# A change to a kernel

A Trainium2 kernel in raw Bass. Each change is traced through the code before it is run; then its result is given, and at the end why.

## The inputs

The reference program's inputs, by name, type and shape:

~~~text
L0_attn_x: float32 [16, 256, 128]
L0_attn_W_in: float32 [128, 256]
L0_attn_conv_x_w: float32 [4, 1, 128]
L0_attn_conv_x_b: float32 [128]
L0_attn_conv_z_w: float32 [4, 1, 128]
L0_attn_conv_z_b: float32 [128]
L0_attn_W_xdbl: float32 [128, 96]
L0_attn_W_dt: float32 [64, 128]
L0_attn_inv_dt: float32 [128]
L0_attn_D: float32 [128]
L0_attn_W_out: float32 [256, 128]
L0_attn_b_out: float32 [128]
L0_ffn_Wqkv: float32 [6, 128, 3072]
L0_ffn_q_scale: float32 [6, 64]
L0_ffn_k_scale: float32 [6, 64]
L0_ffn_Wo: float32 [6, 1024, 128]
L0_ffn_ln_g: float32 [6, 128]
L0_ffn_ln_b: float32 [6, 128]
L0_ffn_W1: float32 [6, 128, 682]
L0_ffn_b1: float32 [6, 682]
L0_ffn_W2: float32 [6, 341, 128]
L0_ffn_b2: float32 [6, 128]
~~~

## The kernel

This version passes the check below. Parts that the changes do not touch are left out, as marked.

~~~python
from contextlib import ExitStack
import numpy as np
import concourse.bass as bass
from concourse import mybir
ALU = mybir.AluOpType
ACT = mybir.ActivationFunctionType
AX_X = mybir.AxisListType.X
F32 = mybir.dt.float32
F32R = mybir.dt.float32r
P = 128
BATCH, SEQ, DIM = 16, 256, 128
TOKENS = BATCH * SEQ
GB = 2
GT = GB * SEQ
GROUPS = TOKENS // GT
TILES = TOKENS // P
DEPTH, HEADS, DH, WINDOW = 6, 16, 64, 32
INNER = HEADS * DH
PAIRS = HEADS // 2
FF = int(DIM * 4 * 2 / 3)
FCH = [(0, 128), (128, 128), (256, FF - 256)]
D_STATE, DT_RANK, D_CONV = 16, 64, 4
# ... lines 23 to 27 left out
UW = 2 * P + WINDOW
# ... lines 29 to 33 left out
AHEAD = 2
STATE_PE = {1: (0, 1), 2: (2, 3, 4), 5: (5,), 7: (6, 7), 9: ('xdbl',), 12: ('dt',)}
# ... lines 36 to 45 stand in the diff
QUADS = PAIRS // 2
KSLOT = 2
# ... lines 48 to 50 left out
CHUNKS = 8
# ... lines 52 to 67 left out
BACK = {"load": 10, "silu": 5, "mul": 8, "transpose": 9, "add": 9, "store": 12}
# ... lines 69 to 118 left out
def build(nc, x_in, W_in, W_xdbl, W_dt, W_out, mvec, Wqkv, Wo, W1, W2, lvec, tabs_c, mask_c, ident_c,
          headsum_c, conv_w, out):
    ctx = ExitStack()
    with ctx:
        def sb(name, shape, dt=F32):
            return ctx.enter_context(nc.sbuf_tensor(name, shape, dt))
        def seqs(ap):
            return ap.rearrange("p (b t) -> p b t", b=GB)
        def sem(name):
            return ctx.enter_context(nc.semaphore(name))
        xT = sb("xT", [P, TOKENS])
        rot = sb("rot", [P, 2 * PAIRS, GT])
        wide = sb("wide", [P, PAIRS, GT])
        sq = sb("sq", [P, NSQ, GT])
        vtok = sb("vtok", [P, 4, INNER])
        wqk_h = sb("wqk_h", [P, NBLK, P], F32R)
        wqk_l = sb("wqk_l", [P, NBLK, P], F32R)
        wv_h = sb("wv_h", [P, INNER], F32R)
        wv_l = sb("wv_l", [P, INNER], F32R)
        w1_h = sb("w1_h", [P, 2 * FF], F32R)
        w1_l = sb("w1_l", [P, 2 * FF], F32R)
# ... lines 140 to 142 left out
        xh = sb("xh", [P, 2, GB, SEQ], F32R)
        xl = sb("xl", [P, 2, GB, SEQ], F32R)
        ab = sb("ab", [P, 2, 2, GT])
        swp = sb("swp", [P, 2, GT])
        sm = sb("sm", [P, 2, 2, UW])
        pr = sb("pr", [P, 4, 2, 2, P + WINDOW])
        pt = sb("pt", [P, 4, 2, 2, P + WINDOW])
        xs2 = sb("xs2", [P, GT])
        rkb = sb("rkb", [P, KSLOT, GT])
        rkb_r = rkb[:, :, :].bitcast(F32R)
        xn_h = sb("xn_h", [P, GT], F32R)
        xn_l = sb("xn_l", [P, GT], F32R)
        gg = sb("gg", [P, 3, GT])
        xs = sb("xs", [P, GT])[:, :]
        xv, xn = gg[:, 0, :], gg[:, 1, :]
        tab = sb("tab", [P, 4, SEQ])
        ltab = sb("ltab", [P, 4, SEQ])
# ... lines 160 to 164 left out
        rsum = sb("rsum", [P, GT])
# ... lines 166 to 177 left out
        bank = [ctx.enter_context(nc.psum_tensor(f"bank{i}", [P, GT], F32)) for i in range(8)]
        k_dram = nc.dram_tensor("k_scratch", (2, 2, 4, GT), F32, kind="Internal").ap()
        c_dram = nc.dram_tensor("c_scratch", (2, D_STATE, GT), F32, kind="Internal").ap()
        s_dram = nc.dram_tensor("s_scratch", (P, TOKENS), F32, kind="Internal").ap()
        wide_f = wide[:, :, :].rearrange("p a n -> p (a n)")
        mx = bank[1][:, UW:UW + 4].rearrange("p (t i) -> p t i", t=2)
        pt_f, pr_f = (t[:, :, :, :, :].rearrange("p a b c d -> p (a b c d)") for t in (pt, pr))
# ... lines 185 to 191 stand in the diff
        w_in = ab[:, 0, 0, 0:2 * P]
        w_xdbl = ab[:, 0, 1, 0:DT_RANK + 2 * D_STATE]
        w_dt = ab[:, 1, 0, 0:P]
        w_out = ab[:, 1, 1, 0:2 * P]
        taps_c = ltab[:, :, :]
        w_conv = sm[:, :, :, :].rearrange("p a b c -> p (a b c)")[:, 0:D_CONV * 2 * P].rearrange("p (k n) -> p k n", k=D_CONV)
        cC = [rot[:, i, :] for i in range(4)] + [sq[:, 4 + i, :] for i in range(4)]
        u, z_act, delta, du = ([rot[:, i, :], rot[:, i + 1, :]] for i in (4, 6, 9, 11))
        xd, yy = rot[:, 8, :], rot[:, 13, :]
# ... lines 201 to 204 left out
        x_back = [raw[:, 0, :], raw[:, 1, :], ab[:, 0, 0, :], ab[:, 0, 1, :], ab[:, 1, 0, :], ab[:, 1, 1, :],
# ... lines 206 to 213 left out
        ln0_xT = sem("ln0_xT")
        conv_made, consts_made = sem("conv_made"), sem("consts_made")
        m_conv, m_silu, m_xdbl, m_xd = (sem(f"m_{n}") for n in ("conv", "silu", "xdbl", "xd"))
        m_dt, m_soft, m_soft2, m_softl, m_delta, m_B = (
            sem(f"m_{n}") for n in ("dt", "soft", "soft2", "softl", "delta", "B"))
        c_kept, c_in = sem("c_kept"), [sem(f"c_in_{r}") for r in range(NC)]
        m_dA, m_dBu, m_scan, m_hC, m_acc, m_y, m_s, m_sout, m_sdma = (
# ... lines 221 to 227 left out
        x_hi, x_split = sem("x_hi"), sem("x_split")
        swap_in = [sem(f"swap_in_{r}") for r in range(2)]
        qk_proj, qk_sq, qk_mul, qk_rot = sem("qk_proj"), sem("qk_sq"), sem("qk_mul"), sem("qk_rot")
# ... lines 231 to 239 left out
        xs_in, xs2_in = sem("xs_in"), sem("xs2_in")
        f_cen, f_xc, f_sq, f_var, f_ln, f_rstd, f_xn, f_gb, f_hi, f_split = (
            sem(f"f_{n}") for n in ("cen", "xc", "sq", "var", "ln", "rstd", "xn", "gb", "hi", "split"))
# ... lines 243 to 246 left out
        credited = [x_hi, x_split, qk_proj, qk_sq, qk_mul, qk_rot, sq_part, sq_clamp,
# ... lines 248 to 304 left out
        def chunk_views(c):
            if c in QK_CHUNKS:
                a = QK_CHUNKS.index(c)
                return (raw[:, c % 2, :].rearrange("p (r n) -> p r n", r=2), qk_chunk(wqk_h, a), qk_chunk(wqk_l, a))
            if c in V_CHUNKS:
                cols = slice(WC * V_CHUNKS.index(c), WC * V_CHUNKS.index(c) + WC)
                return raw[:, c % 2, :], wv_h[:, cols], wv_l[:, cols]
            cols = slice(FF * (c - 6), FF * (c - 6) + FF)
            return raw[:, c % 2, 0:FF], w1_h[:, cols], w1_l[:, cols]
        @block.sync
        def _(sp_e):
# ... lines 316 to 319 left out
            for dst, src in ((w_in, W_in),
                             (taps_c, conv_w[:, :].to_broadcast([P, D_CONV * 2 * P]).rearrange("p (k n) -> p k n", k=D_CONV)),
                             (ident[:, :], ident_c), (mv[:, :], mvec), (w_xdbl, W_xdbl), (w_dt[0:DT_RANK, :], W_dt)):
                sp_e.dma_start(dst, src).then_inc(consts_in, 16)
            load_x(1)
            for dst, src in ((w_out[:, :].rearrange("p (t c) -> p t c", t=2), W_out.rearrange("(t p) c -> p t c", p=P)),
                             (lv_all[:, :], lvec), (tab[:, :, :], tabs_c), (mask[:, :], mask_c),
                             (headsum[:, :, :], headsum_c)):
                sp_e.dma_start(dst, src).then_inc(later_in, 16)
            for g in range(2, GROUPS):
                load_x(g)
            def load_chunk(layer, c):
                done = layer * CHUNKS + c - 1
                if done > 0:
                    sp_e.wait_ge(w_lo, done)
                if c in QK_CHUNKS:
                    a = QK_CHUNKS.index(c)
                    for r in range(2):
                        cols = slice(INNER * r + 2 * P * a, INNER * r + 2 * P * a + 2 * P)
                        sp_e.dma_start(raw[:, c % 2, 2 * P * r:2 * P * r + 2 * P],
                                       Wqkv[bass.ds(layer, 1), :, cols].rearrange("l p n -> p (l n)"))\
                            .then_inc(raw_in[c % 2], 16)
                elif c in V_CHUNKS:
                    c0 = 2 * INNER + WC * V_CHUNKS.index(c)
                    sp_e.dma_start(raw[:, c % 2, :], Wqkv[bass.ds(layer, 1), :, c0:c0 + WC].rearrange("l p n -> p (l n)"))\
                        .then_inc(raw_in[c % 2], 16)
                else:
                    c0 = FF * (c - 6)
                    sp_e.dma_start(raw[:, c % 2, 0:FF], W1[bass.ds(layer, 1), :, c0:c0 + FF].rearrange("l p n -> p (l n)"))\
                        .then_inc(raw_in[c % 2], 16)
            def load_wo(layer):
                sp_e.dma_start(wo[:, :, :], Wo[bass.ds(layer, 1), :, :].rearrange("l (t p) c -> p (l t) c", p=P))\
                    .then_inc(wo_in, 16)
            def load_w2(layer):
                sp_e.dma_start(w2[:, 0:2, :], W2[bass.ds(layer, 1), 0:256, :].rearrange("l (t p) c -> p (l t) c", p=P))\
# ... lines 355 to 360 stand in the diff
                sp_e.dma_start(c_dram[g % 2, :, :], xd[DT_RANK + D_STATE:DT_RANK + 2 * D_STATE, :]).then_inc(c_kept, 16)
            def spread_C(n, g):
                if n == 0:
                    sp_e.wait_ge(c_kept, 16 * g + 16)
                after(sp_e, m_w, g, D_STATE, n + 1 - NC)
                sp_e.dma_start(cC[n % NC], c_dram[g % 2, n:n + 1, :].to_broadcast([P, GT])).then_inc(c_in[n % NC], 16)
            def store_s(g):
                sp_e.wait_ge(m_sout, g + 1)
                sp_e.dma_start(s_dram[:, g * GT:g * GT + GT], s_out).then_inc(m_sdma, 16)
            for c in range(2):
                load_chunk(0, c)
# ... lines 372 to 374 left out
            for g in range(GROUPS):
                for n in range(D_STATE):
# ... lines 377 to 391 stand in the diff
                    sp_e.dma_start(x_back[g].rearrange("p (t c) -> p t c", c=DIM), xv[:, 4 * g:4 * g + 4, :]).then_inc(s_in, 16)
                    sp_e.dma_start(sq[:, g, :], s_dram[:, g * GT:g * GT + GT]).then_inc(s_in, 16)
            def store(g):
                ov = out.rearrange("b (t p) c -> p (b t) c", p=P)
                sp_e.wait_ge(g_out, g + 1 + CREDIT)
# ... lines 397 to 402 stand in the diff
                    made = (n16 + (16 * q + j + 1))
                    sp_e.wait_ge(qk_mul, made)
                    for r in range(2):
                        sp_e.dma_start(swp[r:P:2, j % 2, :], ab[1 - r:P:2, j % 2, 1, :]).then_inc(swap_in[j % 2], 16)
# ... lines 407 to 414 left out
                def spread_k_norm(p, q):
# ... lines 416 to 421 left out
                    for i in range(2):
                        sp_e.dma_start(rkb[64 * i:64 * i + 64, p % KSLOT, :],
                                       k_dram[h, r, 2 * m + i:2 * m + i + 1, :].to_broadcast([64, GT]))\
                            .then_inc(kb_in[p % KSLOT], 16)
                def shift(q):
                    added = (n.n[1] + (q + 1))
                    src = seqs(xT[:, bass.ds(gs[1] * GT, GT)])
                    sp_e.wait_ge(at_add, added)
# ... lines 430 to 442 stand in the diff
                        shift_next(gs[2])
# ... lines 444 to 447 left out
                    if s == AT["k_out"][0] and nxt is not None:
                        keep_k_norms(0, nxt)
                    if s in SPREAD_STEPS and group_of(SPREAD_STEPS[s][0], o) is not None:
                        spread_k_norm(SPREAD_STEPS[s][1], group_of(SPREAD_STEPS[s][0], o))
                    if s in LOAD_AT.get(kind, ()):
                        load_chunk(nl, LOAD_AT[kind][s])
                    if kind == "last" and s == BACK["load"]:
                        load_back()
                    if kind == "drain" and s == BACK["store"]:
                        for g in range(GROUPS - 1):
                            store(g)
# ... lines 459 to 465 left out
            store(GROUPS - 1)
            sp_e.wait_ge(out_dma, 16 * GROUPS)
        @block.tensor
        def _(pe):
            def turn_x(g):
                after(pe, m_soft, g - 1, 1, 0)
                after(pe, m_rl, g - 1, 1, 0)
                if g > 0:
                    pe.wait_ge(ln0_xT, g)
                pe.wait_ge(ln0_xn, 4 * g + 4)
                for t in range(4):
                    mm = pe.transpose(bank[3][:, t * P:t * P + P], xtok[g][:, t, :], ident[:, :])
                mm.then_inc(ln0_tr, 1)
            def prelude(part, g, par):
                if isinstance(part, int):
                    src = seqs(xT[:, bass.ds(g * GT, GT)])
                    i, piece = part // 4, part % 4
                    k, lo, hi = ((1, 0, SEQ), (0, 1, SEQ), (2, 0, SEQ - 1), (3, 0, SEQ - 2))[piece]
                    if part == 0:
                        pe.wait_ge(ln0_xT, g + 1)
                    if piece == 0:
                        after(pe, m_silu, g, 2, i - 1)
                    mm = pe.matmul(seqs(bank[i][:, :])[:, :, lo:hi], w_conv[:, k, i * P:i * P + P],
                                   src[:, :, lo + k - 1:hi + k - 1], start=(piece == 0), stop=(piece == 3),
# ... lines 490 to 492 left out
                if part == "xdbl":
# ... lines 494 to 496 left out
                    pe.matmul(bank[2][0:96, :], w_xdbl, u[par], start=True, stop=True).then_inc(m_xdbl, 1)
                if part == "dt":
# ... lines 499 to 501 left out
                    pe.wait_ge(ln0_xT, min(g + 2, GROUPS))
                    pe.matmul(bank[3][:, :], w_dt[0:DT_RANK, :], xd[0:DT_RANK, :], start=True, stop=True)\
                        .then_inc(m_dt, 1)
            def spread_B(n, g, par):
                if n == 0:
                    after(pe, m_xsplit, g, 1, 1)
                after(pe, m_scan, g, D_STATE, n - 2)
                grown = bank[4 + (g * D_STATE + n) % 3][:, :]
                pe.matmul(grown, pick_B[n], xd_h[par], start=True, stop=False)
                pe.matmul(grown, pick_B[n], xd_l[par], start=False, stop=True).then_inc(m_B, 1)
            def add_pair(k, g):
                after(pe, m_w, g, D_STATE, 2 * k + 2)
                if k not in SINGLE:
                    after(pe, m_hC, g, SUMS, summed(k + 1))
                if k == 0:
                    after(pe, m_y, g, 1, 0)
                parts = (2 * k, 2 * k + 1) if k in SINGLE else (2 * k + 1,)
                for n in parts:
                    mm = pe.matmul(bank[7][:, :], ident[:, :], hC[n % 4], start=(n in (0, 1) and n == parts[0]),
                                   stop=(n == D_STATE - 1))
                mm.then_inc(m_acc, 1)
            def state_out(g, par, more=True):
                after(pe, m_y, g, 1, 1)
                after(pe, m_xsplit, g, 1, 2 if more else 1)
                pe.matmul(bank[2][:, :], w_out[:, 0:P], yy, start=True, stop=False)
                pe.matmul(bank[2][:, :], w_out[:, P:2 * P], z_act[par], start=False, stop=True).then_inc(m_s, 1)
            def group(g, par, more):
# ... lines 529 to 533 left out
                for n in range(D_STATE):
                    if n + 2 < D_STATE:
                        spread_B(n + 2, g, par)
                    elif more:
                        spread_B(n + 2 - D_STATE, following, 1 - par)
                    if n >= 4 and n % 2 == 0:
                        add_pair(n // 2 - 2, g)
                    elif n in (0, 2) and g > 0:
                        add_pair(n // 2 + 6, before)
                    if n == STATE_AT["out"] and g > 0:
                        state_out(before, 1 - par)
# ... lines 545 to 555 left out
            for part in ("xdbl", "dt"):
                prelude(part, 0, 0)
# ... lines 558 to 567 stand in the diff
                pe.wait_ge(g_out, g - 1 + CREDIT)
                for t in range(4):
                    mm = pe.transpose(bank[g % 2][:, t * P:t * P + P], sq[:, g, t * P:t * P + P], ident[:, :])
# ... lines 571 to 579 stand in the diff
                              "var": (f_ln, n1, 1), "g": (f_gelu, n3, 3), "a": (f_h, n3, 3), "dn": (f_add, n1, 1)}
                    before = dict(zip(ROLES, (-3 if prev2 is not None else None, prev2, prev, cur)))
# ... lines 582 to 594 left out
                def project(j, q, bk):
                    if j == 0:
                        pe.wait_ge(x_split, n1 + (q + 1))
# ... lines 598 to 600 left out
                    three_pass(pe, bk[:, :], wqk_h[:, blk, :], wqk_l[:, blk, :],
                               xh[:, 1 - par, :, :].rearrange("p b t -> p (b t)"),
                               xl[:, 1 - par, :, :].rearrange("p b t -> p (b t)")).then_inc(qk_proj, 1)
                def make_v(s):
# ... lines 605 to 616 left out
                    for t in range(2):
                        mm = three_pass(pe, bank[3][:, t * VW:t * VW + VW], xh[:, xb, b, t * P:t * P + P],
                                        xl[:, xb, b, t * P:t * P + P], wv_h[:, cols], wv_l[:, cols])
                    mm.then_inc(v_proj, 1)
                def square_sums(k, q):
                    pe.wait_ge(qk_sq, n16 + (16 * q + 4 * k + 4))
                    for t in range(4):
                        mm = pe.matmul(bank[7][32 * t:32 * t + 32, :], headsum[:, k % 2, :],
# ... lines 625 to 650 left out
                def outputs(s, p, q):
# ... lines 652 to 656 left out
                    for b in range(2):
                        e = 2 * p + b
                        c0 = b * SEQ
                        for t in range(2):
                            cols = slice(c0, c0 + P + WINDOW) if t == 0 else slice(c0 + P, c0 + SEQ)
                            for i in range(2):
                                ch = slice((2 * p + i) * DH, (2 * p + i) * DH + DH)
                                mm = pe.matmul(bank[3][64 * i:64 * i + 64, cols], vtok[:, 2 * b + t, ch],
                                               pt[:, e % 4, i, t, 0:cols.stop - cols.start],
# ... lines 666 to 681 left out
                def up(half, c, q, bk):
                    if half == 1 and c == 0:
# ... lines 684 to 687 left out
                    cols = slice(half * FF + c0, half * FF + c0 + cn)
                    three_pass(pe, bk[0:cn, :], w1_h[:, cols], w1_l[:, cols], xn_h[:, :], xn_l[:, :]).then_inc((f_a, f_g)[half], 1)
                def down(c, q):
                    cn = FCH[c][1]
                    if c == 0 and kind == "first":
# ... lines 693 to 697 left out
                def bank_work(s, whats):
                    k = sum(len(step) for step in BANK_STEPS[:s])
                    for b, (role, what, i, _) in enumerate(BANK_STEPS[s]):
# ... lines 701 to 713 left out
                        elif what in ("g", "a"):
                            up(("a", "g").index(what), i, q, bk)
                        elif what == "dn":
                            down(0, q)
# ... lines 718 to 723 stand in the diff
                    for role, c in due("down", s):
                        if c > 0 and group_of(role, o) is not None:
# ... lines 726 to 745 left out
            pe.wait_ge(w_lo, EARLY)
# ... lines 747 to 749 left out
        def _(act):
# ... lines 751 to 767 left out
            def x_store(g):
                act.wait_ge(ln0_tr, g + 1)
                act.activation(xT[:, g * GT:g * GT + GT], bank[3][:, :], ACT.Copy).then_inc(ln0_xT, 1)
            act.preload_act_table_set("natural_log_exp_and_others")
# ... lines 772 to 779 left out
            def prelude(part, g, par):
                if part == "silu":
                    after(act, m_y, g, 1, -1)
                    after(act, m_s, g, 1, -1)
                    for i, o in enumerate((u[par], z_act[par])):
                        after(act, m_conv, g, 2, i + 1)
                        act.activation(o, bank[i][:, :], ACT.Silu, bias=mv[:, M_CXB + i:M_CXB + i + 1]).then_inc(m_silu, 1)
                    act.preload_act_table_set("natural_log_exp_and_others")
                if part == "xd":
# ... lines 789 to 791 left out
                    act.activation(xd[0:96, :], bank[2][0:96, :], ACT.Copy).then_inc(m_xd, 1)
                    act.activation(xd_h[par], bank[2][0:96, :], ACT.Copy).then_inc(m_xh, 1)
                if part == "soft":
                    after(act, m_dt, g, 1, 1)
                    after(act, m_delta, g, 1, 0)
                    act.activation(sp[0], bank[3][:, :], ACT.Abs, bias=mv[:, M_DT2:M_DT2 + 1]).then_inc(m_soft, 1)
# ... lines 798 to 801 left out
            def state_out(g):
                after(act, m_s, g, 1, 1)
                after(act, m_sdma, g, 16, 0)
                act.activation(s_out, bank[2][:, :], ACT.Identity, bias=mv[:, M_BO:M_BO + 1]).then_inc(m_sout, 1)
            def decay(n, g, par):
                if n == 0:
                    after(act, m_delta, g, 1, 1)
                after(act, m_scan, g, D_STATE, n - 3)
                act.activation(seqs(dA[n % 4])[:, :, 1:SEQ], seqs(delta[par])[:, :, 1:SEQ], ACT.Exp,
                               scale=-float(n + 1)).then_inc(m_dA, 1)
            def split_high(layer, c):
                total = 112 if c % 2 == 0 else 80
                due = {0: 32, 2: 64, 4: 96, 6: 112, 1: 32, 3: 48, 5: 64, 7: 80}[c]
                landed = total * layer + due
                act.wait_ge(raw_in[c % 2], landed)
                src, hi, _ = chunk_views(c)
                act.activation(hi, src, ACT.Copy).then_inc(w_hi, 1)
            def group(g, par, more):
                before = g - 1
                following = g + 1
                for n in range(D_STATE):
                    if n + AHEAD < D_STATE:
                        decay(n + AHEAD, g, par)
                    elif more:
# ... lines 826 to 831 stand in the diff
                        if n == LN_AT["rstd"]:
                            x_rstd(g + 2)
                        if n in (LN_AT["normal"], LN_AT["normal"] + 1):
                            x_normal(g + 2, ((0, 1), (2, 3))[n - LN_AT["normal"]])
                        if n == LN_AT["store"]:
                            x_store(g + 2)
                    if more:
                        for part in STATE_ACT.get(n, ()):
                            prelude(part, following, 1 - par)
                    if g == 0 and n % 2 == 1 and n // 2 < EARLY:
                        split_high(0, n // 2)
            prelude("silu", 0, 0)
            x_store(1)
            for part in ("xd", "soft"):
                prelude(part, 0, 0)
# ... lines 847 to 858 stand in the diff
                    act.wait_ge(qk_mul, n16 + (16 * q + j + 1))
                    if j % 4 == 0 and (cur is not None or j >= 8):
                        act.wait_ge(sq_part, n4 + (4 * q + j // 4 - 1))
                    act.activation(sq[:, j % NSQ, :], use_bank("qk", j)[:, :], ACT.Square).then_inc(qk_sq, 1)
                def probabilities(s):
# ... lines 864 to 868 left out
                    for i in range(2):
                        for t in range(2):
                            cs = slice(0, P) if t == 0 else slice(P, UW)
                            ins = act.activation(pr[:, s % 4, i, t, 0:P + WINDOW * t], sm[:, s % 2, i, cs], ACT.Exp,
# ... lines 873 to 875 left out
                def copy_outputs(p, q):
# ... lines 877 to 879 left out
                    act.activation(wide[:, p, :], bank[3][:, :], ACT.Copy).then_inc(o_sb, 1)
                def copy_v(i, q):
                    c, b = i // 2, i % 2
                    act.wait_ge(v_proj, n8 + (8 * q + i + 1))
                    act.activation(vtok[:, 2 * b:2 * b + 2, c * VW:c * VW + VW],
                                   bank[3][:, :].rearrange("p (t c) -> p t c", t=2), ACT.Copy).then_inc(v_sb, 1)
                def norms(h, q, ln):
# ... lines 887 to 894 left out
                        act.activation(rsum[:, :], rsum[:, :], ACT.Exp, scale=-0.5).then_inc(r_exp, 1)
                    if ln is not None:
# ... lines 897 to 903 stand in the diff
                    for c in range(3):
# ... lines 905 to 907 left out
                                       bias=lv[0:cn, V_B1G + c:V_B1G + c + 1]).then_inc(f_gelu, 1)
                    act.preload_act_table_set("silu_and_others" if kind == "drain" else "natural_log_exp_and_others")
# ... lines 910 to 916 stand in the diff
                        copy_outputs(s // 2 - 3, cur)
                    if s in V_STEPS and group_of(V_STEPS[s][0], o) is not None:
                        copy_v(V_STEPS[s][1], group_of(V_STEPS[s][0], o))
                    if s in SPLIT_AT.get(kind, ()):
                        split_high(nl, SPLIT_AT[kind][s])
# ... lines 922 to 925 left out
                    if kind == "T2" and s == 1:
                        split_high(nl, 7)
                    if s == AT["centred"] and prev is not None:
                        act.wait_ge(f_cen, n1 + (prev + 1))
                        act.activation(xv, use_bank("cen", 0)[:, :], ACT.Square).then_inc(f_sq, 1)
                        act.activation(xn, use_bank("cen", 0)[:, :], ACT.Copy).then_inc(f_xc, 1)
                    if nxt is not None:
                        square(s, nxt)
# ... lines 934 to 936 left out
                    if s == AT["next_high"] and gs[2] is not None:
                        split_high_x(par)
                    if s == AT["ln_k"] and (nxt is not None or prev is not None):
                        norms(0, nxt, prev)
                    if s == AT["high"] and prev is not None:
                        act.wait_ge(f_gb, n1 + (prev + 1))
                        act.activation(xn_h[:, :], xn, ACT.Copy).then_inc(f_hi, 1)
                    if kind == "drain" and s == BACK["silu"]:
# ... lines 945 to 954 stand in the diff
        def _(pool):
            for i, c in enumerate(credited):
                pool.memset(credit[:, i:i + 1], 0.0).then_inc(c, CREDIT)
            def split_low(layer, c):
                made = layer * CHUNKS + c + 1
                pool.wait_ge(w_hi, made)
                src, hi, lo = chunk_views(c)
                pool.tensor_tensor(lo, src, hi.bitcast(F32), ALU.subtract).then_inc(w_lo, 1)
# ... lines 963 to 968 left out
            def weigh(n, g):
                after(pool, m_scan, g, D_STATE, n + 1)
                pool.wait_ge(c_in[n % NC], 16 * (g * D_STATE // NC + n // NC + 1))
# ... lines 972 to 976 left out
                if n % 2 and n // 2 not in SINGLE:
                    after(pool, m_w, g, D_STATE, n + 1)
                    pool.tensor_tensor(hC[n % 4], hC[n % 4], hC[n % 4 - 1], ALU.add).then_inc(m_hC, 1)
            def group(g, par, more):
                following = g + 1
                for n in range(D_STATE):
                    weigh(n, g)
                    if more and n == STATE_AT["delta"]:
# ... lines 985 to 994 stand in the diff
                def normalise(e, q):
                    count = (n16 + (16 * q + e + 1))
                    pool.wait_ge(p_rden, count)
                    ins = pool.tensor_tensor(pr[:, e % 4, :, :, :], pr[:, e % 4, :, :, :],
                                             rden[:, e, :, :].rearrange("p t i -> p i t").unsqueeze(3)
                                             .to_broadcast([P, 2, 2, P + WINDOW]), ALU.mult)
                    ins.then_inc(p_norm, 1)
                def rotate(j, q):
                    pool.wait_ge(swap_in[j % 2], z256 + (256 * q + 32 * (j // 2) + 32))
                    pool.wait_ge(qk_mul, n16 + (16 * q + j + 1))
                    pool.tensor_tensor(rot[:, PAIRS * (j % 2) + j // 2, :], ab[:, j % 2, 0, :], swp[:, j % 2, :],
# ... lines 1006 to 1022 left out
                def split_low_x(buf):
                    made = (n1 + 3 if cur is not None else n1 + 2)
                    pool.wait_ge(x_hi, made)
                    pool.tensor_tensor(xl[:, buf, :, :], seqs(xs2[:, :]), xh[:, buf, :, :].bitcast(F32), ALU.subtract)\
                        .then_inc(x_split, 1)
                def low(q):
# ... lines 1029 to 1034 stand in the diff
                        normalise(s - 2, cur)
                    if s < 2 and cur is not None:
                        rotate(s + 14, cur)
                    if s >= 2 and nxt is not None:
                        rotate(s - 2, nxt)
                    if s - 1 in SPLIT_AT.get(kind, ()):
                        split_low(nl, SPLIT_AT[kind][s - 1])
                    if kind == "T2" and s in (1, 2):
                        split_low(nl, 5 + s)
# ... lines 1044 to 1046 left out
                    if s == AT["next_low"] and gs[2] is not None:
                        split_low_x(par)
                    if prev is not None:
                        if s == AT["norm"]:
# ... lines 1051 to 1058 stand in the diff
        def _(dve):
            chain = [0]
            def linked(ins):
                chain[0] += 1
                ins.then_inc(link["dve"], 1)
                dve.wait_ge(link["dve"], chain[0])
# ... lines 1065 to 1070 stand in the diff
                dve.tensor_reduce(st[g][:, 0, :], xtok[g], AX_X, ALU.add).then_inc(ln0_sum, 1)
                dve.wait_ge(ln0_sum, g + 1)
# ... lines 1073 to 1081 left out
            dve.tensor_scalar(center_w[:, :], ident[:, :], 1.0 / DIM, None, ALU.subtract)
# ... lines 1083 to 1085 left out
            for t, count in picks:
                ins = dve.tensor_copy(t[0:96, 0:count * P].rearrange("p (n c) -> p n c", c=P),
                                      ident[0:96, n:n + count].unsqueeze(2).to_broadcast([96, count, P]))
                n += count
            ins.then_inc(consts_made, 1)
            dve.wait_ge(consts_made, 1)
            for i in range(4):
                dve.memset(seqs(dA[i])[:, :, 0:1], 0.0)
            def prelude(part, g, par):
                if part == "xlow":
                    after(dve, m_xh, g, 1, 1)
                    dve.tensor_tensor(xd_l[par], bank[2][0:96, :], xd_h[par].bitcast(F32), ALU.subtract)\
                        .then_inc(m_xsplit, 1)
                if part == "relu":
                    after(dve, m_dt, g, 1, 1)
                    after(dve, m_soft, g, 1, 1)
                    dve.tensor_scalar(delta[par], bank[3][:, :], mv[:, M_DT2:M_DT2 + 1], 0.0, ALU.add, ALU.max)\
                        .then_inc(m_rl, 1)
            def skip(g, par):
                after(dve, m_acc, g, NPAIR, NPAIR)
                after(dve, m_s, g, 1, 0)
                dve.scalar_tensor_tensor(yy, u[par], mv[:, M_D:M_D + 1], bank[7][:, :], ALU.mult, ALU.add).then_inc(m_y, 1)
            def group(g, par, more):
                before = g - 1
                following = g + 1
                for n in range(D_STATE):
                    grown = bank[4 + (g * D_STATE + n) % 3][:, :]
                    after(dve, m_B, g, D_STATE, n + 1)
# ... lines 1114 to 1116 left out
                    after(dve, m_dA, g, D_STATE, n + 1)
                    after(dve, m_w, g, D_STATE, n + 1 - NH)
                    after(dve, m_dBu, g, D_STATE, n + 1)
                    dve.tensor_tensor_scan(hst[n % NH], dA[n % 4], grown, 0.0,
                                           ALU.mult, ALU.add).then_inc(m_scan, 1)
                    if n == STATE_AT["skip"] and g > 0:
                        skip(before, 1 - par)
# ... lines 1124 to 1129 left out
                            prelude(part, following, 1 - par)
            for n in sorted(STATE_DVE):
# ... lines 1132 to 1138 stand in the diff
                base = layer * 4 + 2 * part
                dve.tensor_copy(lvq[:, part:part + 1], lv_all[:, bass.ds(layer * NVEC + (V_QS + part), 1)]).then_inc(lvq_ok, 1)
# ... lines 1141 to 1145 left out
                made = (base + 2)
                dve.wait_ge(lvq_ok, made)
# ... lines 1148 to 1165 stand in the diff
                dve.tensor_tensor(sq[:, g, :], xT[:, g * GT:g * GT + GT], sq[:, g, :], ALU.mult).then_inc(g_mul, 1)
            def add_back(g):
                dve.wait_ge(g_T, g + 1 + CREDIT)
# ... lines 1169 to 1174 stand in the diff
                def products(j, q):
                    dve.wait_ge(qk_proj, n16 + (16 * q + j + 1))
                    if cur is not None or j >= 2:
                        dve.wait_ge(qk_rot, n16 + (16 * q + j - 1))
                    for i in range(2):
                        ins = dve.tensor_tensor(seqs(ab[:, j % 2, i, :]), seqs(use_bank("qk", j)[:, :]),
                                                ltab[:, 2 * (j % 2) + i:2 * (j % 2) + i + 1, :]
                                                .to_broadcast([P, GB, SEQ]), ALU.mult)
                    ins.then_inc(qk_mul, 1)
                def scale_q(h, q):
                    dve.wait_ge(rq_T, n2 + (2 * q + h + 1))
                    src = use_bank("rqT", h)[:, :].rearrange("p (t r c) -> p t r c", t=4, r=2)[:, :, :, 0:4]
                    up = KUP * QK_SCALE
                    dve.tensor_scalar(rq[:, h, :, :, :], src, up, None, ALU.mult)
                    dve.tensor_scalar(nrq[:, h, :, :, :], src, -up, None, ALU.mult).then_inc(rq_sb, 1)
                def residual(q):
                    dve.wait_ge(at_out, n4 + (4 * q + 4))
                    dst = xT[:, bass.ds(gs[1] * GT, GT)]
                    dve.tensor_tensor(dst, dst, use_bank("wo", 0)[:, :], ALU.add).then_inc(at_add, 1)
                def residual2(q):
                    dve.wait_ge(f_dn, n1 + (q + 1))
                    dst = xT[:, bass.ds(gs[0] * GT, GT)]
# ... lines 1197 to 1201 left out
                def copy_probs(e, q):
# ... lines 1203 to 1205 left out
                    dve.transpose(pt[96:128, e % 4, :, 0, P:P + WINDOW], pr[0:32, e % 4, :, 1, 0:WINDOW])
                    dve.tensor_copy(pt[:, e % 4, :, :, 0:P],
                                    bank[2][:, :].rearrange("p (i t c) -> p i t c", i=2, t=2)).then_inc(p_Tsb, 1)
                def maxima(s):
# ... lines 1210 to 1214 left out
                    for i in range(2):
                        for t in range(2):
                            cs = slice(0, P) if t == 0 else slice(P, UW)
                            ins = dve.tensor_tensor_reduce(sm[:, s % 2, i, cs], bank[i][:, cs], mask[:, cs],
# ... lines 1219 to 1224 left out
                def clamp(h, q):
# ... lines 1226 to 1229 left out
                    dve.tensor_scalar(rsum[:, :], bank[7][:, :], 1e-24, None, ALU.max).then_inc(sq_clamp, 1)
                def gated(c, q):
                    cn = FCH[c][1]
                    dve.wait_ge(f_a, n3 + (3 * q + c + 1))
                    dve.wait_ge(f_gelu, n3 + (3 * q + c + 1))
# ... lines 1235 to 1240 stand in the diff
                        denominators(s - 2, cur)
                    if s < 4 and prev is not None:
# ... lines 1243 to 1251 left out
                    if s >= 1 and nxt is not None:
                        products(s - 1, nxt)
# ... lines 1254 to 1257 left out
                    if s == AT["scale_q"][0] and nxt is not None:
                        scale_q(0, nxt)
# ... lines 1260 to 1264 left out
                    if s == AT["clamp"][0] and nxt is not None:
                        clamp(0, nxt)
# ... lines 1267 to 1274 left out
                        for g in range(GROUPS - 1):
                            gate_state(g, 1 if g < 4 else 2)
# ... lines 1277 to 1295 stand in the diff
def constants():
    half = np.arange(0, DH, 2, dtype=np.float32)
    inv_freq = (np.float32(1.0) / np.float32(10000.0) ** (half / np.float32(DH))).astype(np.float32)
    t = np.arange(SEQ, dtype=np.float32)
    freqs = t[:, None] * inv_freq[None, :]
    base = (half + np.float32(0.4 * DH)) / np.float32(1.4 * DH)
    power = (t - SEQ // 2) / np.float32(WINDOW // 2)
# ... lines 1303 to 1312 left out
    wide = np.arange(P + WINDOW)[None, :] - WINDOW
    def band(k):
        return np.where((k > q) | (k < q - WINDOW), MASKED, 0.0)
# ... lines 1316 to 1329 left out
def kernel(**inputs):
# ... lines 1331 to 1342 left out
    heads = np.concatenate([h * DH + HALVES for h in range(2 * HEADS)] + [np.arange(2 * INNER, 3 * INNER)])
# ... lines 1344 to 1355 left out
~~~

## The check

Each version is built for the chip and then run in the instruction-level simulator with its race detector on. The run must end, and the outputs must be finite and agree with the reference within bounds. A version can fail by a data race, a semaphore race, a deadlock, NaN or inf, wrong values, a read of memory that it has not written, or a refusal by the build. The simulator fills memory that was never written with NaN and refuses most reads of bytes that still belong to an earlier tile.

## Change 1, to the kernel above

~~~diff
--- before.py
+++ after.py
@@ -36,10 +36,11 @@
 STATE_ACT = {8: ('silu',), 10: ('xd',), 13: ('soft',)}
 STATE_DVE = {11: ('xlow',), 13: ('relu',)}
 LN_AT = {'square': 0, 'rstd': 5, 'normal': 5, 'sum': 0, 'shift': 4, 'turn': 8, 'store': 11}
-EARLY_AT = {10: 2, 12: 3, 14: 4, 17: 5, 19: 6}
+TAIL = {"pairs": 1, "out": 3, "skip": 2, "out_sb": 4, "store": 6, "split": (3, 6)}
+EARLY_AT = {10: 2, 12: 3, 14: 4, 17: 5, 19: 6, 21: 7}
 SP_AT = {"state": 14}
 STATE_AT = {'skip': 3, 'out': 4, 'out_sb': 6, 'delta': 13}
-EARLY = 5
+EARLY = 6
 CREDIT = 1
 NH = 4
 VW = INNER // 4
@@ -185,7 +186,8 @@
         xtok = [(pt_f if g < 4 else pr_f)[:, g % 4 * GT:g % 4 * GT + GT].rearrange("p (t c) -> p t c", c=DIM)
                 for g in range(GROUPS)]
         xsq = vtok[:, 0, 0:DIM]
-        picks = [(w1_h[:, :], 5), (w1_l[:, :], 5), (wv_h[:, INNER // 2:], 4), (wv_l[:, INNER // 2:], 2)]
+        picks = [(w1_h[:, :], 5), (w1_l[:, :], 5), (xh[:, 1, :, :].rearrange("p b t -> p (b t)"), 4),
+                 (xl[:, 1, :, :].rearrange("p b t -> p (b t)"), 2)]
         pick_B = [t[0:96, i * P:i * P + P] for t, count in picks for i in range(count)]
         xd_h = (rkb_r[0:96, 0, :], xn_h[0:96, :])
         xd_l = (rkb_r[0:96, 1, :], xn_l[0:96, :])
@@ -355,6 +357,10 @@
                     .then_inc(w2_in, 16)
                 sp_e.dma_start(w2[0:FCH[2][1], 2:3, :], W2[bass.ds(layer, 1), 256:FF, :].rearrange("l p c -> p l c"))\
                     .then_inc(w2_in, 16)
+            def shift_x(x):
+                src = seqs(xT[:, x * GT:x * GT + GT])
+                sp_e.dma_start(seqs(xs2[:, :])[0:64], src[0:64]).then_inc(xs2_in, 16)
+                sp_e.dma_start(seqs(xs2[:, :])[64:128, :, 1:SEQ], src[64:128, :, 0:SEQ - 1]).then_inc(xs2_in, 16)
             def keep_C(g):
                 after(sp_e, m_w, g, D_STATE, -D_STATE)
                 sp_e.wait_ge(m_xd, g + 1)
@@ -377,15 +383,15 @@
                     spread_C(n, g)
                     if g * D_STATE + n in EARLY_AT:
                         load_chunk(0, EARLY_AT[g * D_STATE + n])
+                    if g == GROUPS - 1 and n == 10:
+                        sp_e.wait_ge(ln0_xT, 1)
+                        shift_x(0)
                     if n == SP_AT["state"] and g > 0:
                         store_s(g - 1)
                 if g + 1 < GROUPS:
                     keep_C(g + 1)
-            store_s(GROUPS - 1)
-            sp_e.wait_ge(m_sdma, 16 * GROUPS)
-            for c in range(EARLY + 2, CHUNKS):
-                load_chunk(0, c)
             def load_back():
+                sp_e.wait_ge(m_sdma, 16 * GROUPS)
                 sp_e.wait_ge(sq_part, 4 * ITEMS + CREDIT)
                 sp_e.wait_ge(qk_rot, 16 * ITEMS + CREDIT)
                 for g in range(GROUPS):
@@ -397,6 +403,7 @@
                 sp_e.dma_start(ov[:, 4 * g:4 * g + 4, :], x_back[g].rearrange("p (t c) -> p t c", c=DIM)).then_inc(out_dma, 16)
             def turn(n, o, par, gs, kind, l):
                 prev2, prev, cur, nxt = o
+                first = nxt is not None and cur is None
                 nk, n2, n8, n16 = n.z[64], n.n[2], n.n[8], n.n[16]
                 nl = l + 1
                 def swap(j, q):
@@ -430,13 +437,11 @@
                     sp_e.dma_start(seqs(xs)[0:64], src[0:64]).then_inc(xs_in, 16)
                     sp_e.dma_start(seqs(xs)[64:128, :, 1:SEQ], src[64:128, :, 0:SEQ - 1]).then_inc(xs_in, 16)
                 def shift_next(x):
-                    done = (n.n[1] + 2) if cur is not None else None
-                    src = seqs(xT[:, bass.ds(x * GT, GT)])
-                    if done is not None:
-                        sp_e.wait_ge(x_split, done)
-                    sp_e.dma_start(seqs(xs2[:, :])[0:64], src[0:64]).then_inc(xs2_in, 16)
-                    sp_e.dma_start(seqs(xs2[:, :])[64:128, :, 1:SEQ], src[64:128, :, 0:SEQ - 1]).then_inc(xs2_in, 16)
+                    sp_e.wait_ge(x_split, n.n[1] + (2 if cur is not None else 1))
+                    shift_x(x)
                 for s in range(16):
+                    if first and s == TAIL["store"]:
+                        store_s(GROUPS - 1)
                     if nxt is not None:
                         swap(s, nxt)
                     if s == AT["next_shift"] and gs[2] is not None:
@@ -558,10 +563,6 @@
             pe.wait_ge(consts_made, 1)
             pe.wait_ge(later_in, 16 * NLATER)
             state_groups(pe, group)
-            for k in (6, 7):
-                add_pair(k, GROUPS - 1)
-            state_out(GROUPS - 1, 1, False)
-            pe.wait_ge(m_sout, GROUPS)
             def turn_back(g):
                 pe.wait_ge(sc_bias, 16 * ITEMS + CREDIT)
                 pe.wait_ge(g_mul, g + 1 + CREDIT)
@@ -571,9 +572,11 @@
                 mm.then_inc(g_T, 1)
             def turn(n, o, par, gs, kind, l):
                 prev2, prev, cur, nxt = o
+                first = nxt is not None and cur is None
                 n1, n2, n3, n4, n8, n16 = (n.n[k] for k in (1, 2, 3, 4, 8, 16))
                 if prev is None and cur is not None:
                     pe.wait_ge(w_lo, CHUNKS)
+                    pe.wait_ge(m_sout, GROUPS)
                 chunk0 = ((l + 1) * CHUNKS) if kind in ("T0", "T1", "T2") else None
                 def free_bank(k):
                     reader = {"qk": (qk_sq, n16, 16), "rqT": (rq_sb, n2, 2), "wo": (at_add, n1, 1), "cen": (f_xc, n1, 1), "sum": (sq_clamp, n2, 2),
@@ -718,6 +721,11 @@
                         elif what == "sum":
                             square_sums(2 * i, q)
                 for s in range(16):
+                    if first and s == TAIL["pairs"]:
+                        for n in (6, 7):
+                            add_pair(n, GROUPS - 1)
+                    if first and s == TAIL["out"]:
+                        state_out(GROUPS - 1, 1, False)
                     if cur is not None:
                         scores(s)
                     bank_work(s, ("dn", "wo", "rqT", "cen"))
@@ -826,6 +834,9 @@
                         decay(n + AHEAD - D_STATE, following, 1 - par)
                     if n == STATE_AT["out_sb"] and g > 0:
                         state_out(before)
+                    if g == GROUPS - 1 and n == 8:
+                        act.wait_ge(xs2_in, 32)
+                        act.activation(xh[:, 0, :, :], seqs(xs2[:, :]), ACT.Copy).then_inc(x_hi, 1)
                     if g + 2 < GROUPS:
                         if n in (LN_AT["square"], LN_AT["square"] + 1):
                             x_squares(g + 2, ((0, 1), (2, 3))[n - LN_AT["square"]])
@@ -847,12 +858,12 @@
             for n in range(AHEAD):
                 decay(n, 0, 0)
             state_groups(act, group)
-            state_out(GROUPS - 1)
             def silu(a, b):
                 act.wait_ge(f_add, ITEMS - GROUPS + b + CREDIT)
                 act.activation(xT[:, a * GT:b * GT], xT[:, a * GT:b * GT], ACT.Silu).then_inc(g_silu, 1)
             def turn(n, o, par, gs, kind, l):
                 prev2, prev, cur, nxt = o
+                first = nxt is not None and cur is None
                 n1, n2, n3, n4, n8, n16 = (n.n[k] for k in (1, 2, 3, 4, 8, 16))
                 nl = (l + 1) if kind in ("load", "T0", "T2") else None
                 def square(j, q):
@@ -897,7 +908,7 @@
                         act.wait_ge(f_ln, n1 + (ln + 1))
                         act.activation(xv, xv, ACT.Exp, scale=-0.5).then_inc(f_rstd, 1)
                 def split_high_x(buf):
-                    landed = (n.z[32] + 64 if cur is not None else n.z[32] + 32)
+                    landed = n.z[32] + (96 if cur is not None else 64)
                     act.wait_ge(xs2_in, landed)
                     act.activation(xh[:, buf, :, :], seqs(xs2[:, :]), ACT.Copy).then_inc(x_hi, 1)
                 def gelu(q):
@@ -910,7 +921,13 @@
                 if kind == "T2":
                     act.wait_ge(f_a, n3 - 3)
                     split_high(nl, 6)
+                if prev is None and cur is not None:
+                    act.wait_ge(m_sdma, 16 * GROUPS)
                 for s in range(16):
+                    if first and s == TAIL["out_sb"]:
+                        state_out(GROUPS - 1)
+                    if first and s in TAIL["split"]:
+                        split_high(0, EARLY + TAIL["split"].index(s))
                     if s % 2 == 0 and s < 6 and prev is not None:
                         copy_outputs(s // 2 + 5, prev)
                     if s % 2 == 0 and s >= 6 and cur is not None:
@@ -945,10 +962,7 @@
                         silu(0, 4)
                         silu(4, GROUPS - 1)
                         act.preload_act_table_set("natural_log_exp_and_others")
-            act.preload_act_table_set("natural_log_exp_and_others")
             act.wait_ge(m_B, D_STATE * GROUPS)
-            for c in range(EARLY, CHUNKS):
-                split_high(0, c)
             flow(act, turn, (1, 2, 3, 4, 8, 16), (32,))
             silu(GROUPS - 1, GROUPS)
         @block.gpsimd
@@ -985,10 +999,15 @@
                         prelude(following, 1 - par)
                     if g == 0 and n % 2 == 1 and n // 2 < EARLY:
                         split_low(0, n // 2)
+                    if g == GROUPS - 1 and n == 10:
+                        pool.wait_ge(x_hi, CREDIT + 1)
+                        pool.tensor_tensor(xl[:, 0, :, :], seqs(xs2[:, :]), xh[:, 0, :, :].bitcast(F32), ALU.subtract)\
+                            .then_inc(x_split, 1)
             prelude(0, 0)
             state_groups(pool, group)
             def turn(n, o, par, gs, kind, l):
                 prev2, prev, cur, nxt = o
+                first = nxt is not None and cur is None
                 n1, n2, n8, n16 = (n.n[k] for k in (1, 2, 8, 16))
                 z128, z256 = n.z[128], n.z[256]
                 nl = (l + 1) if kind in ("load", "T0", "T2") else None
@@ -1029,6 +1048,8 @@
                     pool.wait_ge(f_hi, n1 + (q + 1))
                     pool.tensor_tensor(xn_l[:, :], xn, xn_h[:, :].bitcast(F32), ALU.subtract).then_inc(f_split, 1)
                 for s in range(16):
+                    if first and s in TAIL["split"]:
+                        split_low(0, EARLY + TAIL["split"].index(s))
                     if s < 2 and prev is not None:
                         normalise(s + 14, prev)
                     if s >= 2 and cur is not None:
@@ -1051,8 +1072,6 @@
                             normed(prev)
                         if s == AT["low"]:
                             low(prev)
-            for c in range(EARLY, CHUNKS):
-                split_low(0, c)
             pool.wait_ge(lv_ok, 1)
             flow(pool, turn, (1, 2, 8, 16), (128, 256))
         @block.vector
@@ -1065,6 +1084,8 @@
             dve.memset(mean_w[:, :], 1.0 / DIM)
             dve.memset(eps[:, :], 1e-5)
             dve.memset(seqs(xs)[64:128, :, 0:1], 0.0)
+            dve.memset(xh[64:128, 0, :, 0:1].bitcast(F32), 0.0)
+            dve.memset(xl[64:128, 0, :, 0:1].bitcast(F32), 0.0)
             dve.memset(xs2[64:128, :].rearrange("p (b t) -> p b t", b=GB)[:, :, 0:1], 0.0)
             def x_sum(g):
                 dve.wait_ge(x_tok[g], 16)
@@ -1132,7 +1153,6 @@
                 for part in STATE_DVE[n]:
                     prelude(part, 0, 0)
             state_groups(dve, group)
-            skip(GROUPS - 1, 1)
             dve.wait_ge(later_in, 16 * NLATER)
             dve.wait_ge(ln0_xT, GROUPS)
             def layer_tables(layer, part):
@@ -1148,18 +1168,6 @@
             def layer_vectors(layer):
                 dve.tensor_copy(lv[:, :], lv_all[:, bass.ds(layer * NVEC, NVEC)]).then_inc(lv_ok, 1)
                 dve.wait_ge(lv_ok, layer + 1)
-            def split_high_x(g, buf):
-                src = seqs(xT[:, bass.ds(g * GT, GT)])
-                dve.tensor_copy(xh[0:64, buf, :, :], src[0:64])
-                dve.tensor_copy(xh[64:128, buf, :, 1:SEQ], src[64:128, :, 0:SEQ - 1]).then_inc(x_hi, 1)
-            def split_low_x(g, buf, count, half):
-                src = seqs(xT[:, bass.ds(g * GT, GT)])
-                if half == 0:
-                    dve.wait_ge(x_hi, count)
-                    dve.tensor_tensor(xl[0:64, buf, :, :], src[0:64], xh[0:64, buf, :, :].bitcast(F32), ALU.subtract)
-                else:
-                    dve.tensor_tensor(xl[64:128, buf, :, 1:SEQ], src[64:128, :, 0:SEQ - 1],
-                                      xh[64:128, buf, :, 1:SEQ].bitcast(F32), ALU.subtract).then_inc(x_split, 1)
             def gate_state(g, count):
                 dve.wait_ge(g_silu, count)
                 dve.wait_ge(s_in, 32 * GROUPS)
@@ -1169,6 +1177,7 @@
                 dve.tensor_tensor(x_back[g], x_back[g], bank[g % 2][:, :], ALU.add).then_inc(g_out, 1)
             def turn(n, o, par, gs, kind, l):
                 prev2, prev, cur, nxt = o
+                first = nxt is not None and cur is None
                 n1, n2, n3, n4, n8, n16 = (n.n[k] for k in (1, 2, 3, 4, 8, 16))
                 nk = n.z[64]
                 nl = (l + 1) if kind in ("load", "T0", "T2") else None
@@ -1235,6 +1244,15 @@
                     dve.scalar_tensor_tensor(gg[0:cn, c, :], use_bank("a", c)[0:cn, :], lv[0:cn, V_B1A + c:V_B1A + c + 1],
                                              gg[0:cn, c, :], ALU.add, ALU.mult).then_inc(f_h, 1)
                 for s in range(16):
+                    if first and s == TAIL["skip"]:
+                        skip(GROUPS - 1, 1)
+                    if first and s == 0:
+                        dve.memset(xh[64:128, 1, :, 0:1].bitcast(F32), 0.0)
+                        dve.memset(xl[64:128, 1, :, 0:1].bitcast(F32), 0.0)
+                        dve.memset(pr[:, :, :, 0, P:P + WINDOW], 0.0)
+                        dve.memset(pt[:, :, :, 0, P:P + WINDOW], 0.0)
+                    if first and s in (4, 5):
+                        dve.memset(bank[s - 4][:, :], 0.0)
                     if s < 2 and prev is not None:
                         denominators(s + 14, prev)
                     if s >= 2 and cur is not None:
@@ -1277,19 +1295,9 @@
                     if kind == "drain" and s == BACK["add"]:
                         for g in range(GROUPS - 1):
                             add_back(g)
-            dve.memset(xh[64:128, :, :, 0:1].bitcast(F32), 0.0)
-            dve.memset(xl[64:128, :, :, 0:1].bitcast(F32), 0.0)
-            split_high_x(0, 0)
-            for half in range(2):
-                split_low_x(0, 0, CREDIT + 1, half)
             for part in range(2):
                 layer_tables(0, part)
             layer_vectors(0)
-            dve.wait_ge(m_sout, GROUPS)
-            dve.memset(pr[:, :, :, 0, P:P + WINDOW], 0.0)
-            dve.memset(pt[:, :, :, 0, P:P + WINDOW], 0.0)
-            for i in range(2):
-                dve.memset(bank[i][:, :], 0.0)
             flow(dve, turn, (1, 2, 3, 4, 8, 16), (64,))
             gate_state(GROUPS - 1, 3)
             add_back(GROUPS - 1)
~~~

### Trace

1. Hunks in the diff's order.
 - Constants: `TAIL` added, `EARLY_AT` gains 21: 7, `EARLY` goes 5 to 6.
 - `picks` leave wv_h/wv_l for xh[:, 1] and xl[:, 1].
 - SP: `shift_x`; `shift_x(0)` at g=7, n=10; `store_s(7)` moves to step 6 of the first turn; the m_sdma wait moves to `load_back`; the tail chunk loads go; `shift_next` always waits on x_split.
 - PE: add_pair(6), add_pair(7) and state_out(7) move to steps 1 and 3 of the first turn; the m_sout wait moves to the second turn.
 - ACT: xh[:, 0] written at g=7, n=8; split thresholds raised by 32; state_out(7) at step 4; splits 6 and 7 at steps 3 and 6.
 - Pool: xl[:, 0] at g=7, n=10; splits 6 and 7 at steps 3 and 6.
 - DVE: memsets of xh/xl columns early and at step 0; skip(7) at step 2; pr/pt memsets at step 0; banks 0 and 1 at steps 4 and 5; the old split helpers go.

2. Chunks. `load_chunk(0, 7)` runs at g=1, n=5 and waits w_lo >= 6. With EARLY=6, `split_low(0, n // 2)` runs for n=1,3,...,11, so chunk 5 is split in group 0 and w_lo reaches 6. Raw slot 1 is then free. Chunk 6 at 19 waits w_lo >= 5, so chunk 4 has left slot 0. Chunk 5 writes wv columns 512 to 1023, which the picks no longer occupy. This closes.

3. Pick sizes. xh[:, 1] has 2 * 256 = 512 columns and takes 4 * 128 = 512. xl[:, 1] takes 256. The picks are read by every `spread_B`. DVE clears xh[64:128, 1, :, 0:1] at step 0 after its last scan, which waited m_B >= 128. ACT waits m_B >= 128 before its flow, and that covers splits 6 and 7 into w1_h. Closed by m_B.

4. Does the early shift block itself? SP at g=7, n=10 has waited m_w >= 112 + 11 - NC. With NC=8 (cC has eight entries) that is 115. ACT at n=8 has already issued decay(10), so weigh(2) can finish. ACT waits xs2_in 32 = two DMAs of 16. Pool at n=10 waits x_hi >= 2, one credit plus one ACT increment. No cycle.

5. Counts. With n.n[1] = 1 in the first turn, `shift_next` waits x_split 2, which is the credit plus group 0. `split_high_x` waits 64 = 32 for group 0 plus 32 for group 1. Later turns wait 96 relative to their base, one transfer pair more than before. `split_low_x` waits n1 + 2 = 3. These agree. `shift_x` slices by `x * GT:x * GT + GT` where `bass.ds` stood; whether x is a runtime value stands in omitted lines.

6. Which buffers of the state phase does the moved tail still need? `state_out` reads `w_out[:, 0:P]`, `yy`, `w_out[:, P:2 * P]`, `z_act[par]`; `skip` reads u[1]. By the views: yy = rot[13], z_act[1] = rot[7], u[1] = rot[5], and `w_out = ab[:, 1, 1, 0:2 * P]`. The old order kept the first turn behind `pe.wait_ge(m_sout, GROUPS)` and the DVE wait of the same value; both no longer precede the first turn.

7. rot first. Pool `rotate(11)` writes rot[8 + 5] = rot[13], `rotate(14)` writes rot[7], `rotate(10)` writes rot[5]. rotate(11) waits qk_mul for item 11, which waits qk_proj for that projection, behind state_out on the PE queue. The Trainium skill states that matmuls start and complete in program order. Skip precedes those products on DVE. So rot is safe.

8. ab next. DVE runs `products(s - 1, nxt)` for s >= 1, so products(0) at step 1 and products(1) at step 2. For j=1 the output is `ab[:, j % 2, i, :]` with i = 0, 1: ab[:, 1, 0, :] and ab[:, 1, 1, :], all 512 columns. The second covers w_out's 256 columns entirely.

9. What holds products(1) back? `dve.wait_ge(qk_proj, n16 + 2)`, and the qk_rot wait with j=1 is skipped because cur is None and j < 2. Earlier at step 2 DVE does skip(7): m_acc all pairs, m_s >= 7 (group 6's state_out only). After skip nothing mentions m_s 8 or m_sout 8. So only projection 1 gates the write.

10. When is projection 1 issued on PE? BANK_STEPS is left out. Sixteen projections fill sixteen steps and products(j) sits at step j+1, so j at step j fits: projection 1 at step 1, state_out at step 3. state_out further waits m_y 8, which skip increments just before DVE goes on to products(1). Thus no printed wait keeps DVE's overwrite behind PE's read of w_out. state_out(7) can read products of layer 0 in place of W_out. If projection 1 stood behind state_out on PE, the read would come before the overwrite, which the step layout makes unlikely.

11. Banks. `grown` uses 4 + (g*16+n) % 3: scans 13, 14, 15 of group 7 read banks 6, 4, 5. PE's last waits in the state phase are m_scan 125 from spread_B(15) and m_w 124 from add_pair(5). Projection 0 at step 0, before the m_w 126 and 128 waits of step 1, waits x_split and hidden lines. Banks 0 to 3 and 7 have other users, so projection 0 likely uses one of 4 to 6. With m_sout gone, the printed lines do not order projection 0 behind a scan still reading its bank. The Trainium skill says a TensorE write and a VectorE access in one bank and quadrant collide. This is a second likely race; free_bank's body is omitted.

12. Remaining: square_sums on bank 7 waits qk_sq for four items, and the products of the last three follow skip, so it closes. Bank 0/1 memsets are DVE writes with no earlier live reader left from the state phase.

13. Weighing: the w_out overwrite follows from printed views and waits, with the projection schedule the one inferred part. The bank overlap at step 0 supports the same class. Wrong values in s could follow, but the race detector should object first. The forecast is a data race on ab/w_out or on a PSUM bank of the scans.

Verdict before the run: it fails with a data race (chance of passing: 10 in 100).

### Result

The version failed with a data race.

~~~text
PsumBankConflict: PSUM bank conflict (core 0): DVE READ(bank5) and the earlier PE WRITE(bank5) both use PSUM bank 5, partitions 0-31, and nothing orders them: the earlier instruction is PE instruction #478 and engine DVE is only synchronized with PE instructions through #473.
Prior Instruction I-5887 :  PE Matmult out=[dt.float32@bank5_set:[[512, 128], [1, 512]]] in=[dt.float32r@xl_set:[[1024, 128], [1, 512]], dt.float32r@wqk_h_set:[[2048, 128], [1, 128]]] start_tensor_calc=False stop_tensor_calc=True tile_size=(128, 128) tile_position=(0, 0)  update:S[qk_proj]++1
Current Instruction I-49589 : DVE TensorTensor wait:S[m_B]>=128 out=[dt.float32@bank5_set:[[512, 128], [1, 512]]] in=[dt.float32@rot_set+6144:[[8192, 128], [1, 512]], dt.float32@bank5_set:[[512, 128], [1, 512]]] op=AluOpType.mult  update:S[m_dBu]++1
~~~

## Trying a fix

Step 11 found it: qk_proj is the projection's write, and m_B>=128 is state 15's product reading bank5, 4 + 127 % 3. Pairs at step 0 put m_w 128, hence m_scan 128, first. Step 10's w_out overwrite gets m_s 8, with state_out at step 2.

~~~diff
--- before.py
+++ after.py
@@ -37,5 +37,5 @@
 STATE_DVE = {11: ('xlow',), 13: ('relu',)}
 LN_AT = {'square': 0, 'rstd': 5, 'normal': 5, 'sum': 0, 'shift': 4, 'turn': 8, 'store': 11}
-TAIL = {"pairs": 1, "out": 3, "skip": 2, "out_sb": 4, "store": 6, "split": (3, 6)}
+TAIL = {"pairs": 0, "out": 2, "skip": 2, "out_sb": 4, "store": 6, "split": (3, 6)}
 EARLY_AT = {10: 2, 12: 3, 14: 4, 17: 5, 19: 6, 21: 7}
 SP_AT = {"state": 14}
@@ -1247,4 +1247,5 @@
                     if first and s == TAIL["skip"]:
                         skip(GROUPS - 1, 1)
+                        dve.wait_ge(m_s, GROUPS)
                     if first and s == 0:
                         dve.memset(xh[64:128, 1, :, 0:1].bitcast(F32), 0.0)
~~~

PE now passes m_w 128 before any projection, and weigh(15) waited for the last scan. DVE waits for state_out before products(1). The new wait closes no cycle if projection 0 is issued by step 1, which is likely, since state_out needs only skip and earlier PE work. Left-out aliases of s_out or sq may still hide another race, so a pass is likelier than not but unsure. Chance of passing: 66 in 100.

The patched version passed the check.

The run confirms that the patched version has no reported race or deadlock (it was not run on a chip). It cures the bank fault. Projection 0 now also waits for `weigh(15)`, an overlap given up; a PE wait for m_scan 128 after `state_groups(pe, group)` would need less. No run tested the m_s wait or "out": 2 alone, and the w_out overwrite rests on left-out `BANK_STEPS`.

## Why change 1 failed

Before the change, `pe.wait_ge(m_sout, GROUPS)` kept every projection behind DVE's last accesses to the grown banks: it needs `state_out(7)`, hence `skip(7)`, which follows the last scan on DVE. The change moved that wait to the second turn, and the pairs and `state_out(7)` to steps 1 and 3 of the first, while projection 0 writes bank 5 at step 0. The rule comes from the message: two engines' accesses to one bank and partitions need an order.

A chip would be harmed too: the projection can overwrite the grown values, and the Trainium skill's PSUM page says a simultaneous TensorE write and VectorE access in one bank and quadrant raises `PSUM_COLLISION` with bad data (not run).

The trace in hindsight. Step 11 decided it, though it left the projection's bank to omitted lines and step 13 ranked w_out ahead of it. The run stopped at the bank instead.

Step 10's overwrite of w_out rested on an inferred projection schedule, and no run showed it. The patched version orders it all the same, so its pass does not tell whether that overwrite did harm.

Steps 4, 5 and 7 used inferred values (NC = 8, the first turn's base, projection placement).

To carry over. When a phase-ending wait moves so that two phases overlap, list the last accesses of every rotating PSUM bank and see that the next phase's first writer of each bank is ordered after that bank's last access; the old phase's reuse waits may cover only earlier iterations.
